# A change to a kernel

A Trainium2 kernel in raw Bass. Each change is traced through the code before it is run; then its result is given, and at the end why.

## The inputs

From the reference program:

~~~python
kernel_name = 'mk_vit_tower_cls_d1_tok_img1024_r4_3e3c8e'
~~~

The reference program's inputs, by name, type and shape:

~~~text
x: float32 [16, 3, 96, 96]
cls_tok: float32 [1, 1, 256]
L0_tok_W: float32 [768, 256]
L0_attn_slope_rate: float32 [8, 1, 1]
L0_attn_qkvu_w: float32 [1024, 256]
L0_attn_qkvu_b: float32 [1024]
L0_attn_out_w: float32 [256, 256]
L0_attn_out_b: float32 [256]
L0_attn_theta: float32 [8, 1, 32]
L0_ffn_w1: float32 [1024, 256]
L0_ffn_b1: float32 [1024]
L0_ffn_w2: float32 [256, 1024]
L0_ffn_b2: float32 [256]
~~~

## The kernel

This version passes the check below. Parts that the changes do not touch are left out, as marked.

~~~python
from contextlib import ExitStack
import concourse.bass as bass
from concourse import mybir
F32 = mybir.dt.float32
F32R = mybir.dt.float32r
BF16 = mybir.dt.bfloat16
F16 = mybir.dt.float16
ALU = mybir.AluOpType
ACT = mybir.ActivationFunctionType
AX_X, AX_XY = mybir.AxisListType.X, mybir.AxisListType.XY
P = 128
B = 16
IMG, PATCH, CH = 96, 16, 3
GRID = IMG // PATCH
N = GRID * GRID + 1
T = B * N
TT = (T + P - 1) // P
TP = TT * P
TX = (B - 2) * N + P
D = 256
KD = D // P
KF = CH * PATCH * PATCH // P
H, DH = 8, 32
F = 1024
FT = F // P
HB = B // 2
HN = HB * N
GROUP_B = (3, 3, 2)
HG = len(GROUP_B)
GROUPS = 2 * HG
G_FIRST = [N * (HB * (g // HG) + sum(GROUP_B[:g % HG])) for g in range(GROUPS)]
G_TOK = [N * GROUP_B[g % HG] for g in range(GROUPS)]
TILE_GROUP = [max(g for g in range(GROUPS) if G_FIRST[g] < min(P * (i + 1), T)) for i in range(TT)]
NA = H // 2
LN_EPS, RMS_EPS, Q_EPS = 1e-5, 1e-6, 1e-8
MAGIC = 1.5 * 2.0 ** 23
Q_ZERO = 1024.0
Q_MAGIC = MAGIC + 0x6400
TWO_PI = (6.28125, 1.9350051879882812e-3, 3.0198e-07)
PI_SAFE = 3.1415925
C_QKVU, C_B1, C_B2 = 0, 4 * KD, 4 * KD + FT
N_COLS = 5 * KD + FT
R_CLS, R_VB, R_OB = 0, D, 2 * D
N_ROW = 3 * D
GB = max(GROUP_B)
GN = GB * N
S_RAMP, S_TRIL, S_THETA, S_SLOPE = 0, N, 2 * N, 2 * N + KD
N_FIRST = 2 * N + KD + H
S_ID, S_CLS, S_SAME = N_FIRST, N_FIRST + P, N_FIRST + P + TT
N_CONST = N_FIRST + P + TT + GB
N_EARLY = N_CONST + N_COLS + R_VB
CONSTS = 13
W_CHUNKS = 3
W_CUTS = (0, 1, 3, KF)
ACC_BANKS, ACC_BANKS_LATE = (0, 1, 4, 5, 6, 7), (0, 1)
B_TR, B_OUT, B_SCORE = 2, 2, 4
LAST_TILES = 2
FFN1_BANK = [2, 6, 0, 4]
MAX_BANK = (7, 3)
LATE_H, LATE_BANK = 2, 6
WSUM_BANK = 6
def tok(i):
    return min(P, T - P * i)
def vit_block(nc, patches, w_tok, w_qkvu, w_out, w1, w2, early, row, out):
    ctx = ExitStack()
    with ctx:
        def sb(name, shape, dt=F32):
            return ctx.enter_context(nc.sbuf_tensor(name, shape, dt))
        def sem(name):
            return ctx.enter_context(nc.semaphore(name))
        small = sb("small", [P, N_EARLY])
        cst = small[:, 0:N_CONST]
        ident = cst[:, S_ID:S_ID + P]
# ... lines 74 to 77 left out
        q_magic = sb("q_magic", [P, 1])
        minus_magic = sb("minus_magic", [P, 1])
        half_pi = sb("half_pi", [P, 1])
        minus_half = sb("minus_half", [P, TT])
        filler = sb("filler", [P, 512], BF16)
        xraw = sb("xraw", [P, KF * T])
        wtok = sb("wtok", [P, KF, D])
# ... lines 85 to 110 left out
        rms = sb("rms", [P, TT])
# ... lines 112 to 120 left out
        mx1 = sb("mx1", [P, TT])
# ... lines 122 to 124 left out
        deq = sb("deq", [P, 4, FT + KD])
# ... lines 126 to 129 left out
        stats2 = sb("stats2", [P, TT, 6])
        mv2 = sb("mv2", [P, TT, 2])
        veps2 = sb("veps2", [P, TT])
        rstd2 = sb("rstd2", [P, TT])
        h2, xn2 = sb("h2", [P, TT, D]), xn
        wT = wq[:, :, :].rearrange("p k f -> p (k f)").bitcast(F16)
        w1T = wT[:, 0:KD * F].rearrange("p (b c) -> p b c", c=P)
        w2T = wT[:, KD * F:2 * KD * F].rearrange("p (b c) -> p b c", c=P)
        xh = xraw[:, 0:2 * KD * T].rearrange("p (s t) -> p s t", t=T)
        hT = rotT[:, :, :, :].rearrange("p a b t -> p (a b) t")
# ... lines 140 to 142 left out
        ps = ctx.enter_context(nc.psum_tensor("ps", [P, 8, 512], F32))
# ... lines 144 to 149 left out
        consts_set, filler_set = sem("consts_set"), sem("filler_set")
# ... lines 151 to 154 left out
        acc_filled = sem("acc_filled")
        acc_read_dve, acc_read_act = sem("acc_read_dve"), sem("acc_read_act")
# ... lines 157 to 165 left out
        rrms_done = sem("rrms_done")
        ln2_stat, ln2_mv, ln2_veps, ln2_rstd = sem("ln2_stat"), sem("ln2_mv"), sem("ln2_veps"), sem("ln2_rstd")
        mxh_done, mx1_step = sem("mxh_done"), sem("mx1_step")
        xn2_done = sem("xn2_done")
        wmax_done, wscale_done = sem("wmax_done"), sem("wscale_done")
        wT_in = [sem("w1T_in"), sem("w2T_in")]
        deq_step = sem("deq_step")
# ... lines 173 to 178 left out
        ffn1_done, hT_done, hmax_done = sem("ffn1_done"), sem("hT_done"), sem("hmax_done")
        hmx_pool, hmx_dve = sem("hmx_pool"), sem("hmx_dve")
        inv_done = sem("inv_done")
        deq1_done, deq2_done = sem("deq1_done"), sem("deq2_done")
        q2_act, q2_dve = sem("q2_act"), sem("q2_dve")
        resb_act, resb_dve, resb_pool = sem("resb_act"), sem("resb_dve"), sem("resb_pool")
        late_filled = sem("late_filled")
        ffn2_done, res_done, stored = sem("ffn2_done"), sem("res_done"), sem("stored")
        block = ctx.enter_context(nc.Block())
        acc_order = [("tok", i) for i in range(TT)]
# ... lines 189 to 192 left out
        acc_order += [("v", 1, 2), ("u", 1, 0), ("u", 1, 1), ("ssq", 0), ("out", 0), ("ssq", 1), ("out", 1)]
        acc_order += [("ln2", 0), ("ln2", 1), ("ssq", 2), ("out", 2)]
        n_late = len(acc_order)
        last_bank = {("ssq", 3): 6, ("out", 3): 5, ("ssq", 4): 2, ("out", 4): 7, ("hT", 0): 1,
                     ("ln2", 2): 0, ("ln2", 3): 2, ("ln2", 4): 3}
        acc_order += list(last_bank)
        by_act = ("q", "k", "u", "ln2", "hT")
        banks = [ACC_BANKS[n % 6] if n < n_early else ACC_BANKS_LATE[n % 2] if n < n_late else last_bank[what]
                 for n, what in enumerate(acc_order)]
        def acc_bank(*what):
            return banks[acc_order.index(what)]
        def acc_ready(*what):
            return acc_order.index(what) + 1
        def acc_read(n):
            act = acc_order[n][0] in by_act
            return (acc_read_act if act else acc_read_dve,
                    sum((a[0] in by_act) == act for a in acc_order[:n + 1]))
        def read_value(*what):
            return acc_read(acc_order.index(what))[1]
        def last_in_bank(bank, before):
            return max(n for n in range(before) if banks[n] == bank)
        def w_chunk(c):
            return slice(W_CUTS[c], W_CUTS[c + 1])
        def x_cols(i):
            return slice(KF * P * i, KF * P * i + KF * tok(i))
        def first_tiles(ap):
            return ap[:, 0:2 * KF * P].rearrange("p (i c) -> p i c", i=2)
        def x_tile(i):
            return xraw[:, x_cols(i)].rearrange("p (k t) -> p k t", k=KF)
        def group(g):
            return slice(G_FIRST[g], G_FIRST[g] + G_TOK[g])
        def mixed(g):
            return ps[:, B_OUT + g % 2, 0:KD * G_TOK[g]].rearrange("q (k t) -> q k t", k=KD)
        hidden_scaler = "VSVVSVSV"
        @block.sync
        def _(sp):
            for c in range(W_CHUNKS):
                cut = w_chunk(c)
                sp.dma_start(wtok[:, cut, :], w_tok[:, cut, :]).then_inc(wtok_in[c], 16)
                cut = slice(P * W_CUTS[c], P * W_CUTS[c + 1])
                sp.dma_start(first_tiles(xraw)[:, :, cut], first_tiles(patches)[:, :, cut]).then_inc(x01_in[c], 16)
            sp.dma_start(small[:, N_FIRST:N_EARLY], early[:, N_FIRST:N_EARLY]).then_inc(small_in, 16)
            for i in range(2, TT):
                sp.dma_start(xraw[:, x_cols(i)], patches[:, x_cols(i)]).then_inc(x_in[i], 16)
            for k in range(KD):
                sp.dma_start(wq[:, k, :], w_qkvu[:, k, :]).then_inc(wq_in[k], 16)
            sp.dma_start(rowb[:, :], row.partition_broadcast(P)).then_inc(row_late_in, 16)
            sp.dma_start(w1s[:, :, :], w1).then_inc(w1_in, 16)
            sp.dma_start(wo[:, :, :], w_out).then_inc(wo_in, 16)
            sp.dma_start(w2s[:, :, :], w2).then_inc(w2_in, 16)
            for hf in range(2):
                for x in range(2):
                    sp.wait_ge(rot_done, 4 * hf + 2 * x + 2)
                    for c in range(2):
                        sp.dma_start(rotT[:, x, c::2, hf * HN:(hf + 1) * HN],
                                     rot[64 * c:64 * c + 64, x, :, :, hf * HN:(hf + 1) * HN]).then_inc(rotT_in[x][hf], 16)
            for a, (src, dst) in enumerate(((w1q, w1T), (w2q, w2T))):
                sp.wait_ge(wquant_done, 2 * (a + 1))
                sp.dma_start_transpose(dst, src[:, :, :].rearrange("p a b -> p (a b)")).then_inc(wT_in[a], 16)
            for m in range(KD):
                for hf in range(2):
                    cut = slice(hf * HN, (hf + 1) * HN)
                    sp.wait_ge(res_done, 2 * m + hf + 1)
                    sp.dma_start(out[m][:, cut], res[:, m, cut]).then_inc(stored, 16)
            sp.wait_ge(stored, 16 * 2 * KD)
        @block.gpsimd
        def _(pool):
            nc.gpsimd.memset(filler[:, :], 1.0).then_inc(filler_set, 1)
            nc.gpsimd.memset(ones[:, :], 1.0).then_inc(consts_set, 1)
            nc.gpsimd.memset(q_magic[:, :], Q_MAGIC).then_inc(consts_set, 1)
            nc.gpsimd.memset(minus_magic[:, :], -MAGIC).then_inc(consts_set, 1)
            nc.gpsimd.memset(half_pi[:, :], PI_SAFE / 2).then_inc(consts_set, 1)
            nc.gpsimd.memset(ones_h[:, :], 1.0).then_inc(consts_set, 1)
            nc.gpsimd.memset(minus_half[:, :], -0.5).then_inc(consts_set, 1)
            nc.gpsimd.memset(mxh[:, TT - 1:TT], -3e38).then_inc(consts_set, 1)
            nc.gpsimd.memset(mv2[:, TT - 1, :], 0.0).then_inc(consts_set, 1)
            nc.gpsimd.memset(veps2[:, TT - 1:TT], 1.0).then_inc(consts_set, 1)
            for k in range(KD):
                nc.gpsimd.memset(sq[:, k, T:TP], 0.0).then_inc(consts_set, 1)
            for xt in (xT_hi, xT_lo):
                nc.gpsimd.memset(xt[:, :, T:TX].bitcast(F32), 0.0).then_inc(consts_set, 1)
            pool.wait_ge(consts_set, CONSTS)
            def inv_sqrt(dst, src, n):
                return nc.gpsimd.tensor_tensor(dst, src, minus_half[0:n, 0:dst.shape[1]], ALU.pow)
            pool.wait_ge(small_in, 16)
            pool.wait_ge(mask_exp, H)
            heads = decay[0:GN, :, :, :].rearrange("p c a n -> p (c a) n")
# ... lines 280 to 296 left out
            for i in range(TT):
                pool.wait_ge(h_ready, i + 1)
                nc.gpsimd.tensor_tensor(hb[0:tok(i), i, :], h[0:tok(i), i, :], rowb[0:tok(i), R_OB - R_VB:R_OB - R_VB + D],
                                        ALU.add).then_inc(hb_done, 1)
            def scale_weights(a):
                pool.wait_ge(winv_done, a + 1)
                for j in range((0, FT)[a], (FT, FT + KD)[a]):
                    src = w1s[:, j, :] if a == 0 else w2s[:, j - FT, :]
                    nc.gpsimd.tensor_scalar(src, src, winv[:, j:j + 1], MAGIC, ALU.mult, ALU.add).then_inc(wround_done, 1)
            def rms_scale(i):
                pool.wait_ge(acc_read_dve, read_value("ssq", i))
                inv_sqrt(rrms[:, i:i + 1], rms[:, i:i + 1], P).then_inc(rrms_done, 1)
            def ln2_scale(lo, hi):
                pool.wait_ge(ln2_veps, hi)
                inv_sqrt(rstd2[:, lo:hi], veps2[:, lo:hi], P).then_inc(ln2_rstd, 1)
            scale_weights(0)
            rms_scale(0)
            scale_weights(1)
            rms_scale(1)
            ln2_scale(0, 1)
            ln2_scale(1, 2)
            rms_scale(2)
            rms_scale(3)
            ln2_scale(2, 3)
            rms_scale(4)
            ln2_scale(3, TT)
            deq_n = [0]
            def dequant(a):
                cut = (slice(0, FT), slice(FT, FT + KD))[a]
                def then(ins, n=1):
                    deq_n[0] += n
                    ins.then_inc(deq_step, 1)
                    pool.wait_ge(deq_step, deq_n[0])
                pool.wait_ge(inv_done, a + 1)
                nc.gpsimd.tensor_scalar(deq[:, 1, cut], bias_q[:, cut], sc[:, a, 1:2], MAGIC, ALU.mult,
                                        ALU.add).then_inc(deq_step, 1)
                then(nc.gpsimd.tensor_scalar(deq[:, 0, cut], wscale[:, cut], sc[:, a, 0:1], None, ALU.mult), 2)
                then(nc.gpsimd.tensor_tensor(deq[:, 2, cut], deq[:, 1, cut], zero_q[:, cut], ALU.subtract))
                nc.gpsimd.tensor_tensor(deq[:, 3, cut], deq[:, 2, cut], deq[:, 0, cut], ALU.mult)\
                    .then_inc((deq1_done, deq2_done)[a], 1)
# ... lines 337 to 346 left out
            cut = slice(0, FT - 1)
            pool.wait_ge(deq1_done, 1)
            pool.wait_ge(hmax_done, FT - 1)
            nc.gpsimd.tensor_tensor(hmx[:, cut], hmx[:, cut], deq[:, 0, cut], ALU.mult).then_inc(hmx_pool, 1)
            pool.wait_ge(hmx_pool, 1)
            nc.gpsimd.tensor_tensor(hmx[:, cut], hmx[:, cut], deq[:, 3, cut], ALU.add).then_inc(hmx_pool, 1)
            dequant(1)
            pool.wait_ge(deq2_done, 1)
            pool.wait_ge(acc_read_act, read_value("hT", 0))
            pool.wait_ge(q2_dve, hidden_scaler.count("V") + 1)
            cut = slice(0, P * LATE_H)
            for m in range(KD):
                nc.gpsimd.tensor_scalar(xh[:, KD + m, cut], xh[:, KD + m, cut], deq[:, 3, FT + m:FT + m + 1], 1.0,
                                        ALU.add, ALU.mult).then_inc(resb_pool, 1)
        @block.scalar
        def _(act):
            def high(dst, src):
                return nc.scalar.activation(dst, src, ACT.Copy)
            def xT_high(i):
                act.wait_ge(xnT_done, i + 1)
                act.wait_ge(consts_set, CONSTS)
                high(xT_hi[:, :, P * i:P * i + tok(i)],
                     ps[:, B_TR + i % 2, 0:2 * P].rearrange("p (k t) -> p k t", k=KD)[:, :, 0:tok(i)])\
                    .then_inc(xT_hi_done, 1)
# ... lines 371 to 381 left out
            def wq_high(k):
                act.wait_ge(wq_in[k], 16)
                high(wq_hi[:, k, :], wq[:, k, :]).then_inc(wq_hi_done, 1)
            def ln1_apply(i):
                n = tok(i)
                act.wait_ge(ln1_shift, i + 1)
                nc.scalar.activation(xn[0:n, i, :], h[0:n, i, :], ACT.Identity, bias=shift[0:n, i:i + 1],
                                     scale=rstd[0:n, i:i + 1]).then_inc(xn_done, 1)
# ... lines 390 to 399 left out
            def silu(x, hf, m):
                act.wait_ge(acc_filled, acc_ready("qk"[x], hf, m))
                if hf:
                    act.wait_ge(rot_done, 2 * (x + 1))
                col = C_QKVU + 2 * x + m
                nc.scalar.activation(act_qk[:, x, m, :], ps[:, acc_bank("qk"[x], hf, m), 0:HN], ACT.Silu,
                                     bias=vec[:, col:col + 1]).then_inc(acc_read_act, 1)
            def gate(hf, m):
                act.wait_ge(acc_filled, acc_ready("u", hf, m))
                col = C_QKVU + 3 * KD + m
                nc.scalar.activation(u[:, m, hf * HN:(hf + 1) * HN], ps[:, acc_bank("u", hf, m), 0:HN], ACT.Identity,
                                     bias=vec[:, col:col + 1]).then_inc(acc_read_act, 1)
            def squares(g):
                act.wait_ge(y_done, g + 1)
                nc.scalar.activation(sq[:, :, group(g)], mixed(g), ACT.Square).then_inc(sq_done, 1)
# ... lines 415 to 426 left out
            def xh_out(i):
                act.wait_ge(acc_filled, acc_ready("ln2", i))
                nc.scalar.activation(xh[:, 0:KD, P * i:P * i + tok(i)],
                                     ps[:, acc_bank("ln2", i), 0:KD * P].rearrange("p (s t) -> p s t", t=P)[:, :, 0:tok(i)],
                                     ACT.Relu).then_inc(acc_read_act, 1)
            def hT_out():
                n = P * LATE_H
                act.wait_ge(acc_filled, acc_ready("hT", 0))
                nc.scalar.activation(xh[:, KD:2 * KD, 0:n],
                                     ps[:, acc_bank("hT", 0), 0:KD * n].rearrange("p (s t) -> p s t", t=n),
                                     ACT.Copy).then_inc(acc_read_act, 1)
            xT_high(3)
            silu(0, 0, 0)
            ln1_apply(4)
# ... lines 441 to 459 left out
            xh_out(1)
            squares(4)
            squares(5)
            hT_out()
            xh_out(2)
            xh_out(3)
            xh_out(4)
            act.wait_ge(inv_done, 1)
            act.wait_ge(acc_read_act, read_value("ln2", TT - 1))
            nc.scalar.activation(xh[:, KD - 1, HN:T], xh[:, KD - 1, HN:T], ACT.Identity, bias=q_magic[:, :],
                                 scale=sc[:, 0, 1:2]).then_inc(q1_act, 1)
            act.wait_ge(deq1_done, 1)
            for ft in range(FT):
                act.wait_ge(hmax_done, ft + 1)
                b0 = FFN1_BANK[ft % 4]
                nc.scalar.activation(hT[:, ft, :].rearrange("p (a t) -> p a t", a=2), ps[:, b0:b0 + 2, 0:HN], ACT.Relu,
                                     bias=deq[:, 3, ft:ft + 1], scale=deq[:, 0, ft:ft + 1]).then_inc(hT_done, 1)
            act.wait_ge(inv_done, 2)
            for ft in range(FT):
                if hidden_scaler[ft] == "S":
                    act.wait_ge(hT_done, ft + 1)
                    nc.scalar.activation(hT[:, ft, :], hT[:, ft, :], ACT.Identity, bias=q_magic[:, :],
                                         scale=sc[:, 1, 1:2]).then_inc(q2_act, 1)
            act.wait_ge(deq2_done, 1)
            act.wait_ge(late_filled, 1)
            nc.scalar.activation(xh[:, KD, P * LATE_H:T], ps[:, LATE_BANK, 0:T - P * LATE_H], ACT.Identity,
                                 bias=deq[:, 3, FT:FT + 1]).then_inc(resb_act, 1)
        @block.vector
        def _(dve):
            V = nc.vector
            def low(dst, src, hi):
                return V.tensor_tensor(dst, src, hi.bitcast(F32), ALU.subtract)
            def ln1_stats(i):
# ... lines 493 to 504 left out
            def xT_low(i):
                dve.wait_ge(xT_hi_done, i + 1)
                low(xT_lo[:, :, P * i:P * i + tok(i)],
                    ps[:, B_TR + i % 2, 0:2 * P].rearrange("p (k t) -> p k t", k=KD)[:, :, 0:tok(i)],
                    xT_hi[:, :, P * i:P * i + tok(i)]).then_inc(xT_lo_done, 1)
            ang_n = [0]
            def ang_then(ins):
                ang_n[0] += 1
                ins.then_inc(ang_step, 1)
                dve.wait_ge(ang_step, ang_n[0])
            a, r, k = ang[:, 0, :, :], ang[:, 1, :, :], ang[:, 3, :, :]
            def angles_turns():
                dve.wait_ge(first_in, 16)
                for t in range(KD):
                    ang_then(V.tensor_scalar(ang[:, 0, t, :], cst[:, S_RAMP:S_RAMP + N],
                                             cst[:, S_THETA + t:S_THETA + t + 1], None, ALU.mult))
                ang_then(V.tensor_scalar(k, a, 1.0 / 6.283185307179586, MAGIC, ALU.mult, ALU.add))
                ang_then(V.tensor_scalar_sub(k, k, MAGIC))
            def angles_reduce():
                src = a
                for part in TWO_PI:
                    ang_then(V.scalar_tensor_tensor(out=r, in0=k, scalar=-part, in1=src, op0=ALU.mult, op1=ALU.add))
                    src = r
            def angles_end():
                ang_then(V.tensor_scalar(r, r, -PI_SAFE, PI_SAFE, ALU.max, ALU.min))
                V.scalar_tensor_tensor(out=ang[:, 2, :, :], in0=r, scalar=-1.0, in1=r, op0=ALU.mult,
                                       op1=ALU.max).then_inc(ang_ready, 1)
            def wq_low(c):
                k, cut = c // 2, slice(c % 2 * 2 * D, (c % 2 + 1) * 2 * D)
                dve.wait_ge(wq_hi_done, k + 1)
                low(wq_lo[:, k, cut], wq[:, k, cut], wq_hi[:, k, cut]).then_inc(wq_lo_dve, 1)
            def weight_max(a, lo, hi):
                src, first = ((w1s, 0), (w2s, FT))[a]
                dve.wait_ge((w1_in, w2_in)[a], 16)
                V.tensor_reduce(wmax[:, first + lo:first + hi], src[:, lo:hi, :], AX_X, ALU.max,
                                apply_absolute_value=True).then_inc(wmax_done, 1)
            def weight_scales(a):
                cut = (slice(0, FT), slice(FT, FT + KD))[a]
                dve.wait_ge(wmax_done, (1, 3)[a])
                V.tensor_scalar(wscale[:, cut], wmax[:, cut], Q_EPS, 1.0 / 127.0, ALU.max, ALU.mult)\
                    .then_inc(wscale_done, 1)
                dve.wait_ge(wscale_done, a + 1)
                V.reciprocal(winv[:, cut], wscale[:, cut]).then_inc(winv_done, 1)
# ... lines 548 to 562 left out
            def rotate(hf, x):
                for cs in range(2):
                    dve.wait_ge(trig_done, 2)
                    dve.wait_ge(acc_read_act, read_value("qk"[x], hf, 1))
                    tab = trig[:, cs, :, :].unsqueeze(2).to_broadcast([P, KD, HB, N])
                    V.tensor_tensor(rot[:, x, cs, :, hf * HN:(hf + 1) * HN].rearrange("p k (b n) -> p k b n", n=N),
                                    act_qk[:, x, :, :].rearrange("p k (b n) -> p k b n", n=N), tab,
                                    ALU.mult).then_inc(rot_done, 1)
            def values(hf, p):
                dve.wait_ge(acc_filled, acc_ready("v", hf, p))
                V.tensor_tensor(v[:, hf * HG + p, :], ps[:, acc_bank("v", hf, p), 0:D], rowb[:, 0:D],
                                ALU.add).then_inc(acc_read_dve, 1)
            def mask_scores(p):
                dve.wait_ge(score_done, p + 1)
                dve.wait_ge(mask_done, GB)
                if p >= 2:
                    dve.wait_ge(pv_done, p - 1)
                s, n = p % 2, G_TOK[p]
                V.tensor_tensor(em[0:n, s, :, :, 0:n],
                                ps[0:n, B_SCORE + 2 * s:B_SCORE + 2 * s + 2, 0:NA * GN]
                                .rearrange("p c (a n) -> p c a n", a=NA)[:, :, :, 0:n],
                                mask[0:n, :, :, 0:n], ALU.mult).then_inc(em_done, 1)
            def gated(g):
                dve.wait_ge(pv_done, g + 1)
                dve.wait_ge(acc_read_act, read_value("u", g // HG, 1))
                V.tensor_tensor(y[:, :, group(g)], mixed(g), u[:, :, group(g)], ALU.mult).then_inc(y_done, 1)
            def rms_stat(i):
                dve.wait_ge(acc_filled, acc_ready("ssq", i))
                V.tensor_scalar(rms[:, i:i + 1], ps[:, acc_bank("ssq", i), 0:1], 1.0 / D,
                                RMS_EPS, ALU.mult, ALU.add).then_inc(acc_read_dve, 1)
            def residual(i):
                n = tok(i)
                dve.wait_ge(acc_filled, acc_ready("out", i))
                dve.wait_ge(rrms_done, i + 1)
                dve.wait_ge(hb_done, i + 1)
                V.scalar_tensor_tensor(out=h2[0:n, i, :], in0=ps[0:n, acc_bank("out", i), 0:D],
                                       scalar=rrms[0:n, i:i + 1], in1=hb[0:n, i, :],
                                       op0=ALU.mult, op1=ALU.add).then_inc(acc_read_dve, 1)
            def ln2_stats(*tiles):
                dve.wait_ge(consts_set, CONSTS)
                for i in tiles:
                    dve.wait_ge(acc_read_dve, read_value("out", i))
                    V.bn_stats(stats2[0:tok(i), i, :], h2[0:tok(i), i, :]).then_inc(ln2_stat, 1)
                for i in tiles:
                    dve.wait_ge(ln2_stat, i + 1)
                    V.bn_aggr(mv2[0:tok(i), i, :], stats2[0:tok(i), i, :]).then_inc(ln2_mv, 1)
                for i in tiles:
                    dve.wait_ge(ln2_mv, i + 1)
                    V.tensor_scalar_add(veps2[0:tok(i), i:i + 1], mv2[0:tok(i), i, 1:2], LN_EPS).then_inc(ln2_veps, 1)
            def ln2_max(*tiles):
                for i in tiles:
                    V.reduce_max(mxh[0:tok(i), i:i + 1], h2[0:tok(i), i, :], AX_X).then_inc(mxh_done, 1)
            def ln2_apply(i):
                n = tok(i)
                dve.wait_ge(ln2_rstd, min(i, 3) + 1)
                V.tensor_scalar(xn2[0:n, i, :], h2[0:n, i, :], mv2[0:n, i, 0:1], rstd2[0:n, i:i + 1],
                                ALU.subtract, ALU.mult).then_inc(xn2_done, 1)
            rotate(0, 0)
            xT_low(4)
# ... lines 622 to 656 left out
            rms_stat(2)
            gated(5)
            residual(2)
            ln2_stats(2)
            rms_stat(3)
            ln2_max(2)
            residual(3)
            rms_stat(4)
            ln2_stats(3)
            residual(4)
            ln2_stats(4)
            ln2_apply(2)
            ln2_max(3, 4)
            dve.wait_ge(ln2_rstd, 4)
            dve.wait_ge(mxh_done, TT)
            V.tensor_tensor(mx1[:, :], mxh[:, :], mv2[:, :, 0], ALU.subtract).then_inc(mx1_step, 1)
            dve.wait_ge(mx1_step, 1)
            V.tensor_tensor(mx1[:, :], mx1[:, :], rstd2[:, :], ALU.mult).then_inc(mx1_step, 1)
            ln2_apply(3)
            dve.wait_ge(mx1_step, 2)
            V.reduce_max(gm[:, 0, 0:1], mx1[:, :], AX_X).then_inc(mx_done, 1)
            ln2_apply(4)
            steps = [0]
            def then(ins):
                steps[0] += 1
                ins.then_inc(scale_step, 1)
                dve.wait_ge(scale_step, steps[0])
            def act_scale(a):
                dve.wait_ge(mx_spread, a + 1)
                V.reduce_max(gm[:, a, 1:2], ps[:, MAX_BANK[a], 0:P], AX_X).then_inc(gmax_done, 1)
                dve.wait_ge(gmax_done, a + 1)
                then(V.tensor_scalar(sc[:, a, 0:1], gm[:, a, 1:2], Q_EPS, 1.0 / 255.0, ALU.max, ALU.mult))
                V.reciprocal(sc[:, a, 1:2], sc[:, a, 0:1]).then_inc(inv_done, 1)
                dve.wait_ge(inv_done, a + 1)
# ... lines 691 to 711 left out
            def quantise_hidden(ft, cut):
                dve.wait_ge(hT_done, ft + 1)
                V.tensor_scalar(hT[:, ft, cut], hT[:, ft, cut], sc[:, 1, 1:2], Q_MAGIC, ALU.mult,
                                ALU.add).then_inc(q2_dve, 1)
# ... lines 716 to 718 left out
            for ft in range(1, FT):
                if hidden_scaler[ft] == "V":
                    quantise_hidden(ft, slice(0, T))
            dve.wait_ge(deq2_done, 1)
            dve.wait_ge(late_filled, 1)
            V.tensor_scalar(xh[:, KD + 1, P * LATE_H:T], ps[:, LATE_BANK + 1, 0:T - P * LATE_H],
                            deq[:, 3, FT + 1:FT + 2], None, ALU.add).then_inc(resb_dve, 1)
            for m in range(KD):
                dve.wait_ge(resb_pool, m + 1)
                dve.wait_ge((resb_act, resb_dve)[m], 1)
                for hf, cut in enumerate(halves):
                    dve.wait_ge(ffn2_done, 2 * m + hf + 1)
                    V.scalar_tensor_tensor(out=res[:, m, cut], in0=ps[:, 2 * m + hf, 0:HN],
                                           scalar=deq[:, 0, FT + m:FT + m + 1], in1=xh[:, KD + m, cut],
                                           op0=ALU.mult, op1=ALU.add).then_inc(res_done, 1)
        @block.tensor
        def _(pe):
            def acc_slot_free(*what):
                n = acc_order.index(what)
                if banks[n] in banks[:n]:
                    pe.wait_ge(*acc_read(last_in_bank(banks[n], n)))
                if n >= n_late and banks[n] >= B_SCORE:
                    pe.wait_ge(em_done, GROUPS)
                elif n >= n_late and banks[n] >= B_OUT:
                    pe.wait_ge(sq_done, GROUPS)
            def keep_warm(bank, n):
                for _ in range(n):
                    nc.tensor.matmul(ps[:, bank, :], filler[:, 0:P], filler[:, :], start=True, stop=True)
            def split_product(out_, pairs):
                terms = [(l[a], r[b]) for a, b in ((0, 0), (1, 0), (0, 1)) for l, r in pairs]
                for n, (l, r) in enumerate(terms):
                    if n == 2 * KD:
                        pe.wait_ge(xT_lo_done, 3)
                    last = nc.tensor.matmul(out_, l, r, start=n == 0, stop=n == len(terms) - 1)
                return last
            def embed(i, ks=range(KF)):
                n = tok(i)
                for k in ks:
                    last = nc.tensor.matmul(ps[0:n, acc_bank("tok", i), 0:D], x_tile(i)[:, k, :], wtok[:, k, :],
                                            start=k == 0, stop=k == KF - 1)
                if ks[-1] == KF - 1:
                    last.then_inc(acc_filled, 1)
            def transpose_ln1(i):
                pe.wait_ge(xn_done, i + 1)
                if i >= 2:
                    pe.wait_ge(xT_lo_done, i - 1)
                for k in range(KD):
                    last = nc.tensor.transpose(ps[:, B_TR + i % 2, k * P:k * P + tok(i)],
                                               xn[0:tok(i), i, k * P:(k + 1) * P], ident[0:tok(i), 0:tok(i)])
                last.then_inc(xnT_done, 1)
            def channel_proj(name, hf, m):
                acc_slot_free(name, hf, m)
                col = "qkvu".index(name) * D + m * P
                split_product(ps[:, acc_bank(name, hf, m), 0:HN],
                              [((wq_hi[:, k, col:col + P], wq_lo[:, k, col:col + P]),
                                (xT_hi[:, k, hf * HN:(hf + 1) * HN], xT_lo[:, k, hf * HN:(hf + 1) * HN]))
                               for k in range(KD)]).then_inc(acc_filled, 1)
            def value_proj(hf, p):
                acc_slot_free("v", hf, p)
                first = G_FIRST[hf * HG + p]
                split_product(ps[:, acc_bank("v", hf, p), 0:D],
                              [((xT_hi[:, k, first:first + P], xT_lo[:, k, first:first + P]),
                                (wq_hi[:, k, 2 * D:3 * D], wq_lo[:, k, 2 * D:3 * D]))
                               for k in range(KD)]).then_inc(acc_filled, 1)
# ... lines 783 to 813 left out
            def sum_squares(i):
                acc_slot_free("ssq", i)
                pe.wait_ge(sq_done, TILE_GROUP[i] + 1)
                for k in range(KD):
                    last = nc.tensor.matmul(ps[:, acc_bank("ssq", i), 0:1], sq[:, k, P * i:P * (i + 1)], ones[:, :],
                                            start=k == 0, stop=k == KD - 1)
                last.then_inc(acc_filled, 1)
            def out_proj(i, ks=range(KD)):
                acc_slot_free("out", i)
                pe.wait_ge(y_done, TILE_GROUP[i] + 1)
                pe.wait_ge(wo_in, 16)
                for k in ks:
                    last = nc.tensor.matmul(ps[0:tok(i), acc_bank("out", i), 0:D], y[:, k, P * i:P * i + tok(i)],
                                            wo[:, k, :], start=k == 0, stop=k == KD - 1)
                if ks[-1] == KD - 1:
                    last.then_inc(acc_filled, 1)
            def transpose_ln2(i):
                acc_slot_free("ln2", i)
                pe.wait_ge(xn2_done, i + 1)
                for s in range(KD):
                    last = nc.tensor.transpose(ps[:, acc_bank("ln2", i), s * P:s * P + tok(i)],
                                               xn2[0:tok(i), i, s * P:(s + 1) * P], ident[0:tok(i), 0:tok(i)])
                last.then_inc(acc_filled, 1)
            def transpose_h():
                acc_slot_free("hT", 0)
                pe.wait_ge(acc_read_dve, read_value("out", LATE_H - 1))
                for s in range(KD):
                    for i in range(LATE_H):
                        col = P * (s * LATE_H + i)
                        last = nc.tensor.transpose(ps[:, acc_bank("hT", 0), col:col + P],
                                                   h2[:, i, s * P:(s + 1) * P], ident)
                last.then_inc(acc_filled, 1)
            def transpose_late_h():
                pe.wait_ge(hT_done, 6)
                pe.wait_ge(acc_read_dve, read_value("out", TT - 1))
                for s in range(KD):
                    for i in range(LATE_H, TT):
                        col = P * (i - LATE_H)
                        last = nc.tensor.transpose(ps[:, LATE_BANK + s, col:col + tok(i)],
                                                   h2[0:tok(i), i, s * P:(s + 1) * P], ident[0:tok(i), 0:tok(i)])
                last.then_inc(late_filled, 1)
            def sum_weights():
                pe.wait_ge(wT_in[0], 16)
                pe.wait_ge(consts_set, CONSTS)
                for ft in range(FT):
                    for k in range(KD):
                        last = nc.tensor.matmul(ps[:, WSUM_BANK, ft:ft + 1], w1T[:, KD * ft + k, :], ones_h[:, :],
                                                start=k == 0, stop=k == KD - 1)
                last.then_inc(wsum_done, 1)
            def spread_max(a):
                pe.wait_ge(mx_done, a + 1)
                nc.tensor.transpose(ps[:, MAX_BANK[a], 0:P], gm[:, a, 0:1].to_broadcast([P, P]),
                                    ident).then_inc(mx_spread, 1)
# ... lines 867 to 931 left out
            out_proj(3)
            sum_squares(4)
            out_proj(4)
            transpose_h()
            pe.wait_ge(acc_read_dve, read_value("ssq", 4))
            keep_warm(6, 4)
            sum_weights()
            transpose_ln2(2)
            transpose_ln2(3)
            spread_max(0)
            transpose_ln2(4)
            pe.wait_ge(acc_read_act, read_value("hT", 0))
            keep_warm(1, 6)
            for ft in range(FT):
                if ft < 4:
                    for bank in (FFN1_BANK[ft], FFN1_BANK[ft] + 1):
                        pe.wait_ge(*acc_read(last_in_bank(bank, len(acc_order))))
                else:
                    pe.wait_ge(hT_done, ft - 3)
                for hf in range(2):
                    if ft == 0:
# ... lines 953 to 955 left out
                    for k in range(KD):
                        last = nc.tensor.matmul(ps[:, FFN1_BANK[ft % 4] + hf, 0:HN], w1T[:, KD * ft + k, :],
                                                q1[:, k, hf * HN:(hf + 1) * HN], start=k == 0, stop=k == KD - 1)
                last.then_inc(ffn1_done, 1)
            pe.wait_ge(hT_done, 5)
            keep_warm(2, 3)
            spread_max(1)
            transpose_late_h()
            pe.wait_ge(hT_done, FT)
            pe.wait_ge(wT_in[1], 16)
            def add_hidden(ft, m, hf):
                if hidden_scaler[ft] == "V":
                    pe.wait_ge(q2_dve, hf + 1 if ft == 0 else hidden_scaler[:ft + 1].count("V") + 1)
                else:
                    pe.wait_ge(q2_act, hidden_scaler[:ft + 1].count("S"))
                return nc.tensor.matmul(ps[:, 2 * m + hf, 0:HN], w2T[:, FT * m + ft, :],
                                        q2[:, ft, hf * HN:(hf + 1) * HN], start=ft == 0, stop=ft == FT - 1)
# ... lines 973 to 984 left out
_ARGS = ["patches", "w_tok", "w_qkvu", "w_out", "w1", "w2", "early", "row"]
def kernel(x, cls_tok, L0_tok_W, L0_attn_slope_rate, L0_attn_qkvu_w, L0_attn_qkvu_b, L0_attn_out_w, L0_attn_out_b,
# ... lines 987 to 990 left out
    def tiles(a, n):
        return np.ascontiguousarray(np.asarray(a).reshape(n, P, -1).transpose(1, 0, 2))
# ... lines 993 to 998 left out
    def col(a):
        return np.asarray(a).reshape(-1, P).T
# ... lines 1001 to 1011 left out
    arrays = {
# ... lines 1013 to 1018 left out
        "early": np.concatenate([consts, col(L0_attn_qkvu_b), col(L0_ffn_b1), col(L0_ffn_b2),
                                 np.tile(np.asarray(cls_tok).reshape(1, D), (P, 1))], axis=1),
# ... lines 1021 to 1023 left out
    aps = {n: nc.dram_tensor(n, arrays[n].shape, mybir.dt.from_np(arrays[n].dtype), kind="ExternalInput").ap()
           for n in _ARGS}
    out = nc.dram_tensor("out", (KD, P, T), F32, kind="ExternalOutput").ap()
# ... lines 1027 to 1031 left out
~~~

## The check

Each version is built for the chip and then run in the instruction-level simulator with its race detector on. The run must end, and the outputs must be finite and agree with the reference within bounds. A version can fail by a data race, a semaphore race, a deadlock, NaN or inf, wrong values, a read of memory that it has not written, or a refusal by the build. The simulator fills memory that was never written with NaN and refuses most reads of bytes that still belong to an earlier tile.

## Change 1, to the kernel above

~~~diff
--- before.py
+++ after.py
@@ -49,7 +49,7 @@
 S_ID, S_CLS, S_SAME = N_FIRST, N_FIRST + P, N_FIRST + P + TT
 N_CONST = N_FIRST + P + TT + GB
 N_EARLY = N_CONST + N_COLS + R_VB
-CONSTS = 13
+CONSTS = 14
 W_CHUNKS = 3
 W_CUTS = (0, 1, 3, KF)
 ACC_BANKS, ACC_BANKS_LATE = (0, 1, 4, 5, 6, 7), (0, 1)
@@ -78,6 +78,7 @@
         q_magic = sb("q_magic", [P, 1])
         minus_magic = sb("minus_magic", [P, 1])
         half_pi = sb("half_pi", [P, 1])
+        rms_eps = sb("rms_eps", [P, 1])
         minus_half = sb("minus_half", [P, TT])
         filler = sb("filler", [P, 512], BF16)
         xraw = sb("xraw", [P, KF * T])
@@ -131,6 +132,7 @@
         mv2 = sb("mv2", [P, TT, 2])
         veps2 = sb("veps2", [P, TT])
         rstd2 = sb("rstd2", [P, TT])
+        shift2 = sb("shift2", [P, TT])
         h2, xn2 = sb("h2", [P, TT, D]), xn
         wT = wq[:, :, :].rearrange("p k f -> p (k f)").bitcast(F16)
         w1T = wT[:, 0:KD * F].rearrange("p (b c) -> p b c", c=P)
@@ -166,7 +168,7 @@
         rrms_done = sem("rrms_done")
         ln2_stat, ln2_mv, ln2_veps, ln2_rstd = sem("ln2_stat"), sem("ln2_mv"), sem("ln2_veps"), sem("ln2_rstd")
         mxh_done, mx1_step = sem("mxh_done"), sem("mx1_step")
-        xn2_done = sem("xn2_done")
+        xn2_done, xn2_act, ln2_shift = sem("xn2_done"), sem("xn2_act"), sem("ln2_shift")
         wmax_done, wscale_done = sem("wmax_done"), sem("wscale_done")
         wT_in = [sem("w1T_in"), sem("w2T_in")]
         deq_step = sem("deq_step")
@@ -181,7 +183,7 @@
         inv_done = sem("inv_done")
         deq1_done, deq2_done = sem("deq1_done"), sem("deq2_done")
         q2_act, q2_dve = sem("q2_act"), sem("q2_dve")
-        resb_act, resb_dve, resb_pool = sem("resb_act"), sem("resb_dve"), sem("resb_pool")
+        resb_act, resb_dve = sem("resb_act"), sem("resb_dve")
         late_filled = sem("late_filled")
         ffn2_done, res_done, stored = sem("ffn2_done"), sem("res_done"), sem("stored")
         block = ctx.enter_context(nc.Block())
@@ -193,10 +195,11 @@
         acc_order += [("v", 1, 2), ("u", 1, 0), ("u", 1, 1), ("ssq", 0), ("out", 0), ("ssq", 1), ("out", 1)]
         acc_order += [("ln2", 0), ("ln2", 1), ("ssq", 2), ("out", 2)]
         n_late = len(acc_order)
-        last_bank = {("ssq", 3): 6, ("out", 3): 5, ("ssq", 4): 2, ("out", 4): 7, ("hT", 0): 1,
+        last_bank = {("ssq", 3): 6, ("out", 3): 5, ("ssq", 4): 2, ("out", 4): 7,
                      ("ln2", 2): 0, ("ln2", 3): 2, ("ln2", 4): 3}
         acc_order += list(last_bank)
-        by_act = ("q", "k", "u", "ln2", "hT")
+        def by_act(what):
+            return what[0] in ("q", "k", "u", "ln2") or what in (("ssq", 3), ("ssq", 4))
         banks = [ACC_BANKS[n % 6] if n < n_early else ACC_BANKS_LATE[n % 2] if n < n_late else last_bank[what]
                  for n, what in enumerate(acc_order)]
         def acc_bank(*what):
@@ -204,9 +207,9 @@
         def acc_ready(*what):
             return acc_order.index(what) + 1
         def acc_read(n):
-            act = acc_order[n][0] in by_act
+            act = by_act(acc_order[n])
             return (acc_read_act if act else acc_read_dve,
-                    sum((a[0] in by_act) == act for a in acc_order[:n + 1]))
+                    sum(by_act(a) == act for a in acc_order[:n + 1]))
         def read_value(*what):
             return acc_read(acc_order.index(what))[1]
         def last_in_bank(bank, before):
@@ -224,6 +227,7 @@
         def mixed(g):
             return ps[:, B_OUT + g % 2, 0:KD * G_TOK[g]].rearrange("q (k t) -> q k t", k=KD)
         hidden_scaler = "VSVVSVSV"
+        late_parts = ((slice(P * LATE_H, T), LATE_BANK), (slice(0, P * LATE_H), LATE_BANK - 2))
         @block.sync
         def _(sp):
             for c in range(W_CHUNKS):
@@ -262,6 +266,7 @@
             nc.gpsimd.memset(q_magic[:, :], Q_MAGIC).then_inc(consts_set, 1)
             nc.gpsimd.memset(minus_magic[:, :], -MAGIC).then_inc(consts_set, 1)
             nc.gpsimd.memset(half_pi[:, :], PI_SAFE / 2).then_inc(consts_set, 1)
+            nc.gpsimd.memset(rms_eps[:, :], RMS_EPS).then_inc(consts_set, 1)
             nc.gpsimd.memset(ones_h[:, :], 1.0).then_inc(consts_set, 1)
             nc.gpsimd.memset(minus_half[:, :], -0.5).then_inc(consts_set, 1)
             nc.gpsimd.memset(mxh[:, TT - 1:TT], -3e38).then_inc(consts_set, 1)
@@ -304,7 +309,7 @@
                     src = w1s[:, j, :] if a == 0 else w2s[:, j - FT, :]
                     nc.gpsimd.tensor_scalar(src, src, winv[:, j:j + 1], MAGIC, ALU.mult, ALU.add).then_inc(wround_done, 1)
             def rms_scale(i):
-                pool.wait_ge(acc_read_dve, read_value("ssq", i))
+                pool.wait_ge(*acc_read(acc_order.index(("ssq", i))))
                 inv_sqrt(rrms[:, i:i + 1], rms[:, i:i + 1], P).then_inc(rrms_done, 1)
             def ln2_scale(lo, hi):
                 pool.wait_ge(ln2_veps, hi)
@@ -315,11 +320,18 @@
             rms_scale(1)
             ln2_scale(0, 1)
             ln2_scale(1, 2)
+            def ln2_moves(i, calls):
+                n = tok(i)
+                pool.wait_ge(ln2_rstd, calls)
+                nc.gpsimd.tensor_scalar(shift2[0:n, i:i + 1], mv2[0:n, i, 0:1], rstd2[0:n, i:i + 1], -1.0,
+                                        ALU.mult, ALU.mult).then_inc(ln2_shift, 1)
             rms_scale(2)
             rms_scale(3)
+            rms_scale(4)
             ln2_scale(2, 3)
-            rms_scale(4)
+            ln2_moves(2, 3)
             ln2_scale(3, TT)
+            ln2_moves(4, 4)
             deq_n = [0]
             def dequant(a):
                 cut = (slice(0, FT), slice(FT, FT + KD))[a]
@@ -351,13 +363,6 @@
             pool.wait_ge(hmx_pool, 1)
             nc.gpsimd.tensor_tensor(hmx[:, cut], hmx[:, cut], deq[:, 3, cut], ALU.add).then_inc(hmx_pool, 1)
             dequant(1)
-            pool.wait_ge(deq2_done, 1)
-            pool.wait_ge(acc_read_act, read_value("hT", 0))
-            pool.wait_ge(q2_dve, hidden_scaler.count("V") + 1)
-            cut = slice(0, P * LATE_H)
-            for m in range(KD):
-                nc.gpsimd.tensor_scalar(xh[:, KD + m, cut], xh[:, KD + m, cut], deq[:, 3, FT + m:FT + m + 1], 1.0,
-                                        ALU.add, ALU.mult).then_inc(resb_pool, 1)
         @block.scalar
         def _(act):
             def high(dst, src):
@@ -429,12 +434,15 @@
                 nc.scalar.activation(xh[:, 0:KD, P * i:P * i + tok(i)],
                                      ps[:, acc_bank("ln2", i), 0:KD * P].rearrange("p (s t) -> p s t", t=P)[:, :, 0:tok(i)],
                                      ACT.Relu).then_inc(acc_read_act, 1)
-            def hT_out():
-                n = P * LATE_H
-                act.wait_ge(acc_filled, acc_ready("hT", 0))
-                nc.scalar.activation(xh[:, KD:2 * KD, 0:n],
-                                     ps[:, acc_bank("hT", 0), 0:KD * n].rearrange("p (s t) -> p s t", t=n),
-                                     ACT.Copy).then_inc(acc_read_act, 1)
+            def rms_square(i):
+                act.wait_ge(acc_filled, acc_ready("ssq", i))
+                nc.scalar.activation(rms[:, i:i + 1], ps[:, acc_bank("ssq", i), 0:1], ACT.Identity, bias=rms_eps[:, :],
+                                     scale=1.0 / D).then_inc(acc_read_act, 1)
+            def ln2_apply(i, shifts):
+                n = tok(i)
+                act.wait_ge(ln2_shift, shifts)
+                nc.scalar.activation(xn2[0:n, i, :], h2[0:n, i, :], ACT.Identity, bias=shift2[0:n, i:i + 1],
+                                     scale=rstd2[0:n, i:i + 1]).then_inc(xn2_act, 1)
             xT_high(3)
             silu(0, 0, 0)
             ln1_apply(4)
@@ -460,8 +468,11 @@
             xh_out(1)
             squares(4)
             squares(5)
-            hT_out()
+            rms_square(3)
+            rms_square(4)
+            ln2_apply(2, 1)
             xh_out(2)
+            ln2_apply(4, 2)
             xh_out(3)
             xh_out(4)
             act.wait_ge(inv_done, 1)
@@ -481,9 +492,10 @@
                     nc.scalar.activation(hT[:, ft, :], hT[:, ft, :], ACT.Identity, bias=q_magic[:, :],
                                          scale=sc[:, 1, 1:2]).then_inc(q2_act, 1)
             act.wait_ge(deq2_done, 1)
-            act.wait_ge(late_filled, 1)
-            nc.scalar.activation(xh[:, KD, P * LATE_H:T], ps[:, LATE_BANK, 0:T - P * LATE_H], ACT.Identity,
-                                 bias=deq[:, 3, FT:FT + 1]).then_inc(resb_act, 1)
+            for part, (cut, bank) in enumerate(late_parts):
+                act.wait_ge(late_filled, part + 1)
+                nc.scalar.activation(xh[:, KD, cut], ps[:, bank, 0:cut.stop - cut.start], ACT.Identity,
+                                     bias=deq[:, 3, FT:FT + 1]).then_inc(resb_act, 1)
         @block.vector
         def _(dve):
             V = nc.vector
@@ -598,23 +610,26 @@
                 V.scalar_tensor_tensor(out=h2[0:n, i, :], in0=ps[0:n, acc_bank("out", i), 0:D],
                                        scalar=rrms[0:n, i:i + 1], in1=hb[0:n, i, :],
                                        op0=ALU.mult, op1=ALU.add).then_inc(acc_read_dve, 1)
-            def ln2_stats(*tiles):
+            def ln2_sums(i):
+                dve.wait_ge(acc_read_dve, read_value("out", i))
+                V.bn_stats(stats2[0:tok(i), i, :], h2[0:tok(i), i, :]).then_inc(ln2_stat, 1)
+            def ln2_moments(i):
                 dve.wait_ge(consts_set, CONSTS)
-                for i in tiles:
-                    dve.wait_ge(acc_read_dve, read_value("out", i))
-                    V.bn_stats(stats2[0:tok(i), i, :], h2[0:tok(i), i, :]).then_inc(ln2_stat, 1)
-                for i in tiles:
-                    dve.wait_ge(ln2_stat, i + 1)
-                    V.bn_aggr(mv2[0:tok(i), i, :], stats2[0:tok(i), i, :]).then_inc(ln2_mv, 1)
-                for i in tiles:
-                    dve.wait_ge(ln2_mv, i + 1)
-                    V.tensor_scalar_add(veps2[0:tok(i), i:i + 1], mv2[0:tok(i), i, 1:2], LN_EPS).then_inc(ln2_veps, 1)
+                dve.wait_ge(ln2_stat, i + 1)
+                V.bn_aggr(mv2[0:tok(i), i, :], stats2[0:tok(i), i, :]).then_inc(ln2_mv, 1)
+            def ln2_eps(lo, hi):
+                dve.wait_ge(ln2_mv, hi)
+                V.tensor_scalar_add(veps2[:, lo:hi], mv2[:, lo:hi, 1], LN_EPS).then_inc(ln2_veps, hi - lo)
+            def ln2_stats(i):
+                ln2_sums(i)
+                ln2_moments(i)
+                ln2_eps(i, i + 1)
             def ln2_max(*tiles):
                 for i in tiles:
                     V.reduce_max(mxh[0:tok(i), i:i + 1], h2[0:tok(i), i, :], AX_X).then_inc(mxh_done, 1)
             def ln2_apply(i):
                 n = tok(i)
-                dve.wait_ge(ln2_rstd, min(i, 3) + 1)
+                dve.wait_ge(ln2_rstd, i + 1)
                 V.tensor_scalar(xn2[0:n, i, :], h2[0:n, i, :], mv2[0:n, i, 0:1], rstd2[0:n, i:i + 1],
                                 ALU.subtract, ALU.mult).then_inc(xn2_done, 1)
             rotate(0, 0)
@@ -657,25 +672,26 @@
             rms_stat(2)
             gated(5)
             residual(2)
-            ln2_stats(2)
-            rms_stat(3)
+            ln2_sums(2)
+            ln2_moments(2)
+            ln2_eps(2, 3)
+            residual(3)
+            ln2_sums(3)
             ln2_max(2)
-            residual(3)
-            rms_stat(4)
-            ln2_stats(3)
             residual(4)
-            ln2_stats(4)
-            ln2_apply(2)
+            ln2_sums(4)
+            ln2_moments(3)
+            ln2_moments(4)
+            ln2_eps(3, TT)
             ln2_max(3, 4)
             dve.wait_ge(ln2_rstd, 4)
             dve.wait_ge(mxh_done, TT)
             V.tensor_tensor(mx1[:, :], mxh[:, :], mv2[:, :, 0], ALU.subtract).then_inc(mx1_step, 1)
             dve.wait_ge(mx1_step, 1)
             V.tensor_tensor(mx1[:, :], mx1[:, :], rstd2[:, :], ALU.mult).then_inc(mx1_step, 1)
-            ln2_apply(3)
             dve.wait_ge(mx1_step, 2)
             V.reduce_max(gm[:, 0, 0:1], mx1[:, :], AX_X).then_inc(mx_done, 1)
-            ln2_apply(4)
+            ln2_apply(3)
             steps = [0]
             def then(ins):
                 steps[0] += 1
@@ -720,12 +736,12 @@
                 if hidden_scaler[ft] == "V":
                     quantise_hidden(ft, slice(0, T))
             dve.wait_ge(deq2_done, 1)
-            dve.wait_ge(late_filled, 1)
-            V.tensor_scalar(xh[:, KD + 1, P * LATE_H:T], ps[:, LATE_BANK + 1, 0:T - P * LATE_H],
-                            deq[:, 3, FT + 1:FT + 2], None, ALU.add).then_inc(resb_dve, 1)
+            for part, (cut, bank) in enumerate(late_parts):
+                dve.wait_ge(late_filled, part + 1)
+                V.tensor_scalar(xh[:, KD + 1, cut], ps[:, bank + 1, 0:cut.stop - cut.start],
+                                deq[:, 3, FT + 1:FT + 2], None, ALU.add).then_inc(resb_dve, 1)
             for m in range(KD):
-                dve.wait_ge(resb_pool, m + 1)
-                dve.wait_ge((resb_act, resb_dve)[m], 1)
+                dve.wait_ge((resb_act, resb_dve)[m], len(late_parts))
                 for hf, cut in enumerate(halves):
                     dve.wait_ge(ffn2_done, 2 * m + hf + 1)
                     V.scalar_tensor_tensor(out=res[:, m, cut], in0=ps[:, 2 * m + hf, 0:HN],
@@ -829,27 +845,20 @@
                     last.then_inc(acc_filled, 1)
             def transpose_ln2(i):
                 acc_slot_free("ln2", i)
-                pe.wait_ge(xn2_done, i + 1)
+                pe.wait_ge(*((xn2_done, 1), (xn2_done, 2), (xn2_act, 1), (xn2_done, 3), (xn2_act, 2))[i])
                 for s in range(KD):
                     last = nc.tensor.transpose(ps[:, acc_bank("ln2", i), s * P:s * P + tok(i)],
                                                xn2[0:tok(i), i, s * P:(s + 1) * P], ident[0:tok(i), 0:tok(i)])
                 last.then_inc(acc_filled, 1)
-            def transpose_h():
-                acc_slot_free("hT", 0)
-                pe.wait_ge(acc_read_dve, read_value("out", LATE_H - 1))
+            def transpose_h(part):
+                cut, bank = late_parts[part]
+                pe.wait_ge(hT_done, (6, FT)[part])
+                pe.wait_ge(acc_read_dve, read_value("out", TT - 1))
+                tiles = range(cut.start // P, (cut.stop + P - 1) // P)
                 for s in range(KD):
-                    for i in range(LATE_H):
-                        col = P * (s * LATE_H + i)
-                        last = nc.tensor.transpose(ps[:, acc_bank("hT", 0), col:col + P],
-                                                   h2[:, i, s * P:(s + 1) * P], ident)
-                last.then_inc(acc_filled, 1)
-            def transpose_late_h():
-                pe.wait_ge(hT_done, 6)
-                pe.wait_ge(acc_read_dve, read_value("out", TT - 1))
-                for s in range(KD):
-                    for i in range(LATE_H, TT):
-                        col = P * (i - LATE_H)
-                        last = nc.tensor.transpose(ps[:, LATE_BANK + s, col:col + tok(i)],
+                    for i in tiles:
+                        col = P * i - cut.start
+                        last = nc.tensor.transpose(ps[:, bank + s, col:col + tok(i)],
                                                    h2[0:tok(i), i, s * P:(s + 1) * P], ident[0:tok(i), 0:tok(i)])
                 last.then_inc(late_filled, 1)
             def sum_weights():
@@ -932,15 +941,14 @@
             out_proj(3)
             sum_squares(4)
             out_proj(4)
-            transpose_h()
-            pe.wait_ge(acc_read_dve, read_value("ssq", 4))
-            keep_warm(6, 4)
+            pe.wait_ge(*acc_read(acc_order.index(("ssq", 4))))
+            keep_warm(6, 3)
             sum_weights()
             transpose_ln2(2)
             transpose_ln2(3)
             spread_max(0)
             transpose_ln2(4)
-            pe.wait_ge(acc_read_act, read_value("hT", 0))
+            pe.wait_ge(*acc_read(last_in_bank(1, len(acc_order))))
             keep_warm(1, 6)
             for ft in range(FT):
                 if ft < 4:
@@ -960,8 +968,9 @@
             pe.wait_ge(hT_done, 5)
             keep_warm(2, 3)
             spread_max(1)
-            transpose_late_h()
+            transpose_h(0)
             pe.wait_ge(hT_done, FT)
+            transpose_h(1)
             pe.wait_ge(wT_in[1], 16)
             def add_hidden(ft, m, hf):
                 if hidden_scaler[ft] == "V":
~~~

### Trace

1. Hunks, in order:
- `CONSTS` 13 to 14; new `rms_eps` [P,1], `shift2` [P,TT].
- New semaphores `xn2_act`, `ln2_shift`; `resb_pool` removed.
- `("hT", 0)` leaves `last_bank`; `by_act` becomes a function that puts ssq 3 and 4 on ACT.
- `late_parts` = (256:592, bank 6), (0:256, bank 4).
- Pool: `rms_eps` memset, `rms_scale` wait, `ln2_moves`, order of scales, residual bias block removed.
- ACT: `hT_out` removed; `rms_square`, `ln2_apply` added; two-part residual copy.
- DVE: `ln2_stats` split; `ln2_eps` writes all partitions; the tail is reordered; two-part residual copy.
- PE: `transpose_ln2` waits, `transpose_h(part)`, `keep_warm(6, 3)`, new bank 1 wait.

2. Constants. T = 16·37 = 592, TT = 5, tok(4) = 80. Increments on `consts_set`: ones, q_magic, minus_magic, half_pi, rms_eps, ones_h, minus_half, mxh, mv2, veps2 make 10, plus 2 for `sq` and 2 for `xT`: 14. It agrees. The two new SBUF tensors hold 24 bytes per partition.

3. Accumulator order. The tail is ssq3, out3, ssq4, out4, ln2 2, 3, 4. PE prints `out_proj(3)`, `sum_squares(4)`, `out_proj(4)`, then the three transposes; ssq3 is issued in left-out lines. ACT increments `acc_read_act` for ln2 1, ssq3, ssq4, ln2 2, 3, 4, matching the list. DVE does ssq2, out2, out3, out4, also matching. Removing hT moves only later indices, and the tail's counts on `acc_filled`, `acc_read_act` and `acc_read_dve` are derived from the list.

4. Bank reuse. Does `keep_warm(6, 3)` overwrite ssq3? The wait on ssq4's ACT count includes ssq3's read, since that count is one higher. ln2 3 in bank 2 waits for ssq4's read through `acc_slot_free`. Bank 1 was last used by ssq2 or out2, and `last_in_bank(1, len(acc_order))` names that reader before `keep_warm(1, 6)`. Spread max 0 in bank 7 follows `mx_done`, which lies behind `residual(4)`. These hold.

5. Late transposes. Part 0: tiles 2, 3, 4, columns 0, 128, 256 of banks 6 and 7, after `hT_done` 6, so ft 5 has been read. Part 1: tiles 0, 1 into banks 4 and 5, after `hT_done` 8, so ft 7 has been read. ACT reads banks 6 then 4, DVE reads 7 then 5, and FFN2 writes banks 0 to 3. `late_filled` reaches 1 then 2 from PE alone. The final loop waits for 2 on `resb_act` or `resb_dve`, so all 592 columns of `xh[:, KD + m, :]` are written. The removed Pool block leaves no waiter on `resb_pool`.

6. Pool to ACT handoff. `ln2_moves(2, 3)` waits for `ln2_rstd` 3, after `ln2_scale(2, 3)`; it computes -mean·rstd for 128 rows. `ln2_moves(4, 4)` uses rows 0 to 79 after the fourth scale. ACT waits for `ln2_shift` 1 and 2. h2 tile 2 is ordered through `ln2_stat`, `ln2_mv`, `ln2_veps`, `ln2_rstd`, `ln2_shift`. SBUF operands are legal on Pool; ACT takes [P,1] pointers for bias and scale.

7. Is there a cycle? ACT `ln2_apply(2, 1)` needs Pool, which first does `rms_scale(4)`, needing ACT `rms_square(4)`, earlier in ACT's queue and fed by `sum_squares(4)`. DVE `residual(4)` needs `rrms_done` 5, which comes before `ln2_scale(2, 3)`. PE's ln2 2 needs `xn2_act` 1; ACT's `xh_out(2)` follows, then `ln2_apply(4, 2)`, whose shift needs `ln2_veps` 5 from DVE. PE's ln2 3 needs `xn2_done` 3, from DVE after `mx_done`, which waits for nothing later on PE. Then `spread_max(0)`, ln2 4 with `xn2_act` 2. No cycle among the printed lines.

8. DVE statistics. `ln2_moments(3)` waits for `ln2_stat` 4, `ln2_moments(4)` for 5, and `ln2_eps(3, TT)` for `ln2_mv` 5, adding 2: `ln2_veps` is 5. `ln2_scale(3, TT)` waits for 5. The hidden calls for tiles 0 and 1 now need a single argument; those lines are left out, and the separate scales (0,1), (1,2) are compatible with that.

9. What of the rows 80 to 127 of tile 4? Before, `veps2[0:tok(i), i:i + 1]` left them at the memset 1.0, so rstd2 was 1. Now `V.tensor_scalar_add(veps2[:, lo:hi], mv2[:, lo:hi, 1], LN_EPS)` covers them. `mv2[:, TT - 1, :]` was set to 0.0 and bn_aggr writes only rows 0 to 79. So veps2 there is 0 + 1e-5, replacing the 1.0. This read is of written memory, and DVE has waited for `CONSTS`, so it is not a race or an unwritten read.

10. Follow those rows. `inv_sqrt(rstd2[:, lo:hi], veps2[:, lo:hi], P)` gives (1e-5)^-0.5 = 316.2. `mxh[:, TT - 1:TT]` holds -3e38 there, because `ln2_max(4)` writes only 80 rows. The first mx1 step gives -3e38 - 0 = -3e38, finite. The second, `V.tensor_tensor(mx1[:, :], mx1[:, :], rstd2[:, :], ALU.mult)`, gives -3e38·316.2 = -9.5e40. The fp32 limit is 3.4e38, so the result is -inf in 48 elements, on every schedule and every input.

11. Does it spread? `V.reduce_max(gm[:, 0, 0:1], mx1[:, :], AX_X)` takes the larger of columns 0 to 4; columns 0 to 3 are finite in those rows, so gm and the scale stay finite and right. The outputs themselves would be unaffected. The infinity is an intermediate written to SBUF by one instruction and read by the next.

12. Weighing. Counts, banks and handoffs close. The riskiest new PSUM write, part 1 into banks 4 and 5, is closed by `pe.wait_ge(hT_done, (6, FT)[part])`. The certain fault is the overflow of the padding rows of `mx1`, since the 1.0 that protected the -3e38 sentinel is overwritten by 1e-5. The forecast is an inf on the way; the doubt is whether an infinity that the maximum absorbs is caught.

Verdict before the run: it produces NaN or inf (chance of passing: 33 in 100).

### Result

The version produced NaN or inf.

~~~text
NonfiniteError: mx1 has 48 nonfinite elements, 7.5%
~~~

## Trying a fix

Step 10 found it: the 48 elements are rows 80 to 127 of `mx1` column 4, and 48 of 640 is 7.5%. The sentinel needs headroom for a factor of 316.2; lowering it to -1e30 keeps the joint `ln2_eps(3, TT)`.

~~~diff
--- before.py
+++ after.py
@@ -270,5 +270,5 @@
             nc.gpsimd.memset(ones_h[:, :], 1.0).then_inc(consts_set, 1)
             nc.gpsimd.memset(minus_half[:, :], -0.5).then_inc(consts_set, 1)
-            nc.gpsimd.memset(mxh[:, TT - 1:TT], -3e38).then_inc(consts_set, 1)
+            nc.gpsimd.memset(mxh[:, TT - 1:TT], -1e30).then_inc(consts_set, 1)
             nc.gpsimd.memset(mv2[:, TT - 1, :], 0.0).then_inc(consts_set, 1)
             nc.gpsimd.memset(veps2[:, TT - 1:TT], 1.0).then_inc(consts_set, 1)
~~~

The padding rows now give -1e30·316.2, about -3.2e32, which is finite and should stay below the values of columns 0 to 3, so the maximum is unchanged. No count, wait or space total moves. The remaining risk is a second fault after `mx1`, in the late transposes or the residual parts, that the early stop hid; the printed waits there appear closed. Chance of passing: 90 in 100.

The patched version passed the check.

The run passed in the simulator (not on a chip), which confirms the cause and shows no second fault there. The patch cures the overflow itself: the product of the padding rows is now finite. It gives up no overlap and no part of the change, only sentinel range. The word "lowering" in the try fits only the magnitude of the sentinel: its value rises from -3e38 to -1e30. The value that the `veps2` memset writes stays unused, as `ln2_eps(3, TT)` overwrites it, though its increment still counts in `CONSTS`. Limiting that write to the valid rows, which takes one instruction per tile, was another place to mend and was not tried.

## Why change 1 failed

The deciding rule is fp32 range arithmetic from the code; that an intermediate infinity fails the run comes from the message. By the code the infinity would not reach the scale or the output. Only the check is known to object; the version was not run on a chip.

The trace in hindsight. Steps 9 and 10 decided it, and both hold. Step 3 rested on left-out lines for the issue of ssq 3, and step 8 for the calls of tiles 0 and 1. The result settles the doubt of step 12: an infinity that the maximum absorbs is still reported. The patched version supports the other closings, such as the late transposes and the Pool to ACT handoff, in the simulator only. The trace named no second fault, and the run showed none.

To carry over. When a per-tile operation limited to the valid rows is widened to all partitions, recompute the padding rows from their memset values through each later operation, above all where a sentinel such as -3e38 is multiplied by the result.
